# A change to a kernel

A Trainium2 kernel in raw Bass. Each change is traced through the code before it is run; then its result is given, and at the end why.

## The inputs

From the reference program:

~~~python
kernel_name = 'mk_hybrid_d1_jaxref_r8_54b01c'
~~~

The reference program's inputs, by name, type and shape:

~~~text
L0_attn_a_x: float32 [16, 256, 128]
L0_attn_a_Wq: float32 [128, 128]
L0_attn_a_bq: float32 [128]
L0_attn_a_Wk: float32 [128, 128]
L0_attn_a_bk: float32 [128]
L0_attn_a_Wv: float32 [128, 128]
L0_attn_a_bv: float32 [128]
L0_attn_a_Wo: float32 [128, 128]
L0_attn_a_bo: float32 [128]
L0_attn_b_w_attn: float32 [128, 384]
L0_attn_b_b_attn: float32 [384]
L0_attn_b_w_proj: float32 [128, 128]
L0_attn_b_b_proj: float32 [128]
L0_ffn_w_gate: int32 [384, 128]
L0_ffn_w_up: int32 [384, 128]
L0_ffn_w_down: int32 [128, 384]
~~~

## The kernel

This version passes the check below. Parts that the changes do not touch are left out, as marked.

~~~python
from contextlib import ExitStack
import concourse.bass as bass
from concourse import mybir
import numpy as np
F32 = mybir.dt.float32
BF16 = mybir.dt.bfloat16
F32R = mybir.dt.float32r
I32 = mybir.dt.int32
ALU = mybir.AluOpType
ACT = mybir.ActivationFunctionType
AX = mybir.AxisListType
B, T, D, H = 16, 256, 128, 16
HD = D // H
P = 128
TT = T // P
HIDDEN = 384
NC_H = HIDDEN // P
EPS = 1e-5
SCALE = float(np.float32(1.0) / np.sqrt(np.float32(HD)))
STACKS = 4
PARTS = 3
STACK = PARTS * PARTS * HD
SHIFTED = STACK + PARTS
MASK_ROWS = 53
MASKED = SHIFTED + MASK_ROWS
REST = P - 2 * MASK_ROWS
MASK_PIECES = ((0, 48), (48, MASK_ROWS))
NEG = -1.0e30
BISECTIONS = 28
W_SCALE = float(np.float32(1.0 / 127.0))
Q = 4
SEM = 16
ITEMS = 2 * B
V_ROW = 544
NEAR = 3
GROUPS = 3
WA = dict(q=0, qs=128, k=256, ks=384, bq=512, bqs=513, bk=514, bks=515, v=516, o=644, bvc=772, bo=900)
WA_COLS = 1028
WB = dict(q=0, k=128, v=256, o=384, bq=512, bk=513, bv=514, bvc=642, bo=770)
WB_COLS = 898
CC = dict(ident=0, cos=128, sin=384, invk=640, seg=896)
CC_COLS = 1152
CO = dict(mask=0, maskT=128, key_rows=256, query_rows=512)
CO_COLS = 768
ONCE = dict(set_v=-14, ones=-31, bulk=-22, sum_bias=20, fold_bias=22, cast_masks=24, cast_weights=40)
X_REST = {-22: (3, 5), 1: (5, 8), 27: (8, 12), 43: (12, 16)}
WARM_UP = 24
SPARE = {-16: 46, -10: 10}
SPARE_SCORES = 3
SPARE_END = 29
def x_piece(n):
    return sum(first <= n for first, end in X_REST.values()) - 1
SPLIT = ITEMS - 2
TAIL_SPARE = {16 * (ITEMS - 1) + 55: 8, 16 * (ITEMS - 1) + 62: 6}
def wide(n):
    return n == ITEMS - 1
def act_probs(n, j):
    return n * H + j + 1 if n < SPLIT else SPLIT * H + (n - SPLIT) * (H // 2) + j // 2 + 1
def dve_probs(n, j):
    return (n - SPLIT) * (H // 2) + (j + 1) // 2
class Places:
    pass
def allocate(nc, ctx):
    m = Places()
    def sb(name, shape, dt=F32):
        return ctx.enter_context(nc.sbuf_tensor(name, shape, dt))
# ... lines 67 to 99 left out
    m.f_rstd = sb("f_rstd", [P, TT])
# ... lines 101 to 107 left out
    m.ts = sb("rope_sin_terms", [P, 2, T])
# ... lines 109 to 121 left out
    m.xb = sb("x_plus_bias", [P, TT, D])
# ... lines 123 to 130 left out
    m.t1 = sb("up_tanh", [P, 3, T])
    m.hid = sb("hidden", [P, NC_H, T])
    m.z_max, m.low, m.width, m.mid, m.z_sum = (sb(n, [P, TT]) for n in ("z_max", "low", "width", "mid", "z_sum"))
    m.z_rows, m.z_work = m.tc, m.ts
    m.banks = ctx.enter_context(nc.psum_tensor("banks", [P, 8, 512], F32))
    m.passed = {e.engine: ctx.enter_context(nc.semaphore(f"passed_{n}"))
                for n, e in (("sp", nc.sync), ("pool", nc.gpsimd), ("dve", nc.vector), ("act", nc.scalar), ("pe", nc.tensor))}
    return m
def v_windows(v, tt):
    return v[:, tt, 0:32 * H].rearrange("p (h c) -> p h c", c=32)
def v_soft(v, tt, first):
    halves = v[:, tt, 0:528].rearrange("p (g x) -> p g x", g=2)[:, :, 0:256]
    return halves.rearrange("p g (e c) -> p g e c", c=32)[:, :, :, first:first + HD]
def v_plain(v, tt):
    groups = v[:, tt, 0:V_ROW].rearrange("p (g x) -> p g x", g=Q)[:, :, 0:128]
    return groups.rearrange("p g (i c) -> p g i c", c=32)[:, :, :, 0:HD]
def is_soft(n):
    return n < B
def wait(eng, s, value):
    if value > 0:
        eng.wait_ge(s, value)
FIRST_STEP = -32
LAST_STEP = 16 * (ITEMS - 1) + 96
AT = dict(a_bn=-29, a_aggr=-28, a_rstd=-27, a_norm=-24, xT=-23, q=-21, k=-18, v=-17,
          cos_q=-21, sin_q=-21, cos_k=-18, sin_k=-18, take_v=-13,
          split_q=-18, split_k=-16, store_q=-15, store_k=-12, load_q=-12, load_k=-8,
          tau=16, shift_split_soft=17, shift_split_plain=18, excess=20, shift=23, load_shift=24,
          pass2=30, pv=36, pv_pairs=40, take_out=49, store_out=50, load_out=53, invert=57, store_rden=57, load_rden=60,
          xb=66, normalise=65, proj=71, residual=72, f_bn=72, f_aggr=73, f_rstd=75, f_norm=76,
          fxT=78, gu0=82, gu1=84, gu2=86, up0=83, up1=84, up2=87, hid0=85, hid1=87, hid2=89,
          down=91, f_residual=92, store_x=92)
PLAIN = dict(a_bn=-30, a_norm=-25, v=-16, take_v=-14, store_k=-13, load_q=-13, shift_split_plain=20, shift=22,
             load_shift=23, load_rden=61, xb=67, f_aggr=72, up1=85, hid1=89, down=92)
LATE = ("xb", "proj", "residual", "f_bn", "f_aggr", "f_rstd", "f_norm", "fxT", "gu0", "gu1", "gu2", "up0", "up1", "up2",
        "hid0", "hid1", "hid2", "down", "f_residual", "store_x")
EARLIER_LAST = ("xb", "proj", "residual", "f_bn", "f_aggr", "f_rstd", "f_norm")
SECOND = dict(a_bn=-17, a_aggr=-17, a_rstd=-17, a_norm=-16, xT=-15, q=-14, cos_q=-14, sin_q=-14,
              k=-13, cos_k=-13, sin_k=-13, v=-10, take_v=-9, split_q=-13, split_k=-12, store_q=-7, load_q=-5,
              store_k=-5, load_k=-2)
def turn(n, what):
    if n == 1 and what in SECOND:
        return SECOND[what]
    nearer = min(16, 4 * (n - B + 1)) if n >= B and what in LATE else 0
    if n == ITEMS - 1 and what in EARLIER_LAST:
        nearer = 20
    at = AT[what] if is_soft(n) else PLAIN.get(what, AT[what])
    return 16 * n + at - nearer
TURNS = {what: {turn(n, what): n for n in range(ITEMS)} for what in AT}
def due(step, what):
    return TURNS[what].get(step)
def spare_products(step):
    if step in SPARE:
        return SPARE[step]
    return SPARE_SCORES if 0 <= step < SPARE_END and not any(dense_uses(step)) else 0
DENSE_USES = ("q", "k", "v", "fxT", "shift", "gu0", "gu1", "gu2", "xT", "down", "proj")
DENSE_BANKS = (5, 6, 7)
def dense_uses(step):
    for use in DENSE_USES:
        n = due(step, use)
        if n is not None and (use != "k" or is_soft(n)):
            yield use, n
def number_dense_uses():
    order = [u for step in range(FIRST_STEP, LAST_STEP) for u in dense_uses(step)]
    return {u: divmod(i, len(DENSE_BANKS)) for i, u in enumerate(order)}
def q_steps(n):
    return 4 * min(n, B) + 3 * max(n - B, 0)
def wait_apart(m, eng, s, value):
    if not isinstance(value, int):
        eng.wait_ge(s, value)
        eng.sem_inc(m.passed[eng.engine], 1)
    elif value > 0:
        eng.wait_ge(s, value)
class Programs:
    pass
def general_programs(nc, ctx, m, io):
    def sem(name):
        return ctx.enter_context(nc.semaphore(f"g_{name}"))
# ... lines 208 to 234 left out
    f_rstd = sem("f_rstd")
# ... lines 236 to 245 left out
    q_image = nc.dram_tensor("g_q_image", [5, P, T], BF16, kind="Internal").ap()
    k_image = nc.dram_tensor("g_k_image", [PARTS, P, T], BF16, kind="Internal").ap()
# ... lines 248 to 261 left out
    USES = ("xT", "q", "v", "shift", "proj")
    def used(b, use):
        return b * len(USES) + USES.index(use)
    def tile(x, b, tt):
        return x[:, bass.ds(b * TT + tt, 1), :].rearrange("p o d -> p (o d)")
    def batches(eng, batch):
        batch(0)
        with eng.Fori(1, B) as b:
            batch(b)
# ... lines 271 to 291 left out
    def pool_program(pool):
        def split(b, which):
            step, done, store, each = ((q_step, q_split, q_stored, 2 * SEM), (k_step, k_split, k_stored, SEM))[which]
            qk = m.qk[:, which, :]
            wait_apart(m, pool, dense_free, used(b, "q") + 1)
            wait_apart(m, pool, store, b * each)
            pool.tensor_copy(m.parts[:, 0, which, :], qk).then_inc(step, 1)
            wait_apart(m, pool, step, b * 3 + 1)
            pool.tensor_tensor(qk, qk, m.parts[:, 0, which, :], ALU.subtract).then_inc(step, 1)
            wait_apart(m, pool, step, b * 3 + 2)
            pool.tensor_copy(m.parts[:, 1, which, :], qk).then_inc(step, 1)
            wait_apart(m, pool, step, b * 3 + 3)
            pool.tensor_tensor(m.parts[:, 2, which, :], qk, m.parts[:, 1, which, :], ALU.subtract).then_inc(done, 1)
        def batch(b):
# ... lines 306 to 328 left out
            wait_apart(m, pool, f_eps, b + 1)
            pool.tensor_tensor(m.f_rstd[:, :], m.f_ve[:, :], m.neghalf[:, 0:TT], ALU.pow).then_inc(f_rstd, 1)
        batches(pool, batch)
    def dve_program(dve):
        def bisect_head(b, h):
# ... lines 334 to 376 left out
            if h == 0:
                wait_apart(m, dve, shift_split, b)
            dve.tensor_scalar(m.nm[:, 0, h, :], m.z_sum[:, :], -1.0, None, ALU.mult).then_inc(reduced, 1)
        def batch(b):
            for tt in range(TT):
# ... lines 382 to 386 left out
            for tt in range(TT):
                dve.tensor_scalar(m.a_xhat[:, tt, :], tile(m.x, b, tt), m.a_mv[:, tt, 0:1], m.a_rstd[:, tt:tt + 1],
                                  ALU.subtract, ALU.mult).then_inc(xhat_ready, 1)
            wait_apart(m, dve, dense_full, used(b, "q") + 1)
            dve.tensor_scalar(m.qk[:, 0, :], dense[:, 0:T], w[:, at["bq"]:at["bq"] + 1], SCALE, ALU.add, ALU.mult)
# ... lines 392 to 400 left out
            for h in range(H):
                bisect_head(b, h)
            wait_apart(m, dve, dense_full, used(b, "proj") + 1)
            wait_apart(m, dve, xb_ready, b * TT + TT)
            dve.tensor_tensor(m.x2[:, bass.ds(b * TT, TT), :], dense[:, 0:TT * D].rearrange("p (q d) -> p q d", q=TT),
                              m.xb[:, :, :], ALU.add).then_inc(dense_free, 1)
            wait_apart(m, dve, dense_free, (b + 1) * len(USES))
            for tt in range(TT):
                dve.bn_stats(m.f_stats[:, tt, :], tile(m.x2, b, tt)).then_inc(f_stats, 1)
            wait_apart(m, dve, f_stats, b * TT + TT)
            for tt in range(TT):
                dve.bn_aggr(m.f_mv[:, tt, :], m.f_stats[:, tt, :]).then_inc(f_var, 1)
            wait_apart(m, dve, f_rstd, b + 1)
            for tt in range(TT):
                dve.tensor_scalar(m.f_xhat[:, tt, :], tile(m.x2, b, tt), m.f_mv[:, tt, 0:1], m.f_rstd[:, tt:tt + 1],
                                  ALU.subtract, ALU.mult).then_inc(f_xhat, 1)
            for c in range(NC_H):
                wait_apart(m, dve, f_gate_read, b * NC_H + (c + 1))
                dve.scalar_tensor_tensor(m.t1[:, 0, :], m.th[:, 0, :], 1.0, gate_up_bank[:, T:2 * T], ALU.add,
                                         ALU.mult).then_inc(f_times, 1)
                wait_apart(m, dve, f_times, b * NC_H + (c + 1))
                dve.tensor_tensor(m.hid[:, c, :], m.t1[:, 0, :], m.g05[:, 0, :], ALU.mult).then_inc(f_hidden, 1)
            wait_apart(m, dve, f_down, b + 1)
            dve.tensor_tensor(m.x2[:, bass.ds(b * TT, TT), :], turn_bank[:, 0:TT * D].rearrange("p (q d) -> p q d", q=TT),
                              m.x2[:, bass.ds(b * TT, TT), :], ALU.add).then_inc(f_done, 1)
        batches(dve, batch)
    def act_program(act):
        def batch(b):
# ... lines 429 to 442 left out
            for c in range(NC_H):
                wait_apart(m, act, f_gate_up, b * NC_H + (c + 1))
                act.activation(m.th[:, 0, :], gate_up_bank[:, 0:T], ACT.Tanh, scale=0.5)
                act.activation(m.g05[:, 0, :], gate_up_bank[:, 0:T], ACT.Copy, scale=0.5).then_inc(f_gate_read, 1)
        batches(act, batch)
    def pe_program(pe):
        def batch(b):
# ... lines 450 to 503 left out
            wait_apart(m, pe, ot_ready, b + 1)
            wait_apart(m, pe, dense_free, used(b, "proj"))
            for tt in range(TT):
                ins = pe.matmul(dense[:, tt * D:(tt + 1) * D], m.ob[:, 0, tt * P:(tt + 1) * P], w[:, at["o"]:at["o"] + D],
# ... lines 508 to 514 left out
            for c in range(NC_H):
                wait_apart(m, pe, f_hidden, b * NC_H + c)
                pe.matmul(gate_up_bank[:, 0:T], gate_w[:, c * P:(c + 1) * P], m.f_xT[:, :], start=True, stop=True)
                pe.matmul(gate_up_bank[:, T:2 * T], up_w[:, c * P:(c + 1) * P], m.f_xT[:, :], start=True, stop=True)\
                  .then_inc(f_gate_up, 1)
            wait_apart(m, pe, f_hidden, b * NC_H + NC_H)
            for tt in range(TT):
                for c in range(NC_H):
# ... lines 523 to 533 left out
def main_phase(nc, ctx, m, io):
    def sem(name):
        return ctx.enter_context(nc.semaphore(name))
# ... lines 537 to 568 left out
    f_rstd = sem("f_rstd")
# ... lines 570 to 582 left out
    first_q_loaded = sem("first_q_loaded")
    first_k_loaded = sem("first_k_loaded")
    scores_ready = sem("scores_ready")
    reduced = sem("reduced")
    tau_step = sem("tau_step")
    excess_ready = sem("excess_ready")
    shift_step = sem("shift_step")
    shift_split = sem("shift_split")
    shift_rows = sem("shift_rows")
    shifted_ready = sem("shifted_ready")
    probs_ready = sem("probs_ready")
    odd_probs_ready = sem("odd_probs_ready")
    pv_done = sem("pv_done")
    ot_ready = sem("ot_ready")
    ot_stored = sem("ot_stored")
    oc_loaded = sem("oc_loaded")
    den_loaded = sem("den_loaded")
    rden_ready = sem("rden_ready")
    rden_stored = sem("rden_stored")
    rden_loaded = sem("rden_loaded")
    ocn_ready = sem("ocn_ready")
    xb_ready = sem("xb_ready")
    gate_read = sem("gate_read")
    hid_ready = sem("hid_ready")
    out_stored = sem("out_stored")
    flag_step = sem("flag_step")
    counted = sem("counted")
    main_done = sem("main_done")
    q_image = nc.dram_tensor("q_image", [5, P, T], BF16, kind="Internal").ap()
    k_image = nc.dram_tensor("k_image", [PARTS, P, T], BF16, kind="Internal").ap()
    o_image = nc.dram_tensor("o_image", [2, Q, 4, HD, T], F32, kind="Internal").ap()
    r_image = nc.dram_tensor("r_image", [H, T], F32, kind="Internal").ap()
    q_rows = q_image.rearrange("s (d h) t -> (s d) h t", h=H)
    k_rows = k_image.rearrange("s (d h) t -> (s d) h t", h=H)
    x_d = io["x"].rearrange("b (t p) d -> p (b t) d", p=P)
    out_d = io["out"].rearrange("b (t p) d -> p (b t) d", p=P)
    ident = m.cc[:, CC["ident"]:CC["ident"] + P]
    score_banks = m.banks[:, 0:2, :]
    shifted_banks = m.banks[:, 2:4, :]
    out_bank = m.banks[:, 4, :]
    def shifted_bank(n, j):
        if wide(n) and j % 4 >= 2:
            return score_banks[:, j % 2, :]
        return shifted_banks[:, j % 2, :]
    gate_w, up_w = (m.w_gate_up[:, n * HIDDEN:(n + 1) * HIDDEN] for n in range(2))
    down_w = m.wf[:, 2 * HIDDEN:3 * HIDDEN]
    place = number_dense_uses()
    def bank(use, n):
        return m.banks[:, DENSE_BANKS[place[use, n][1]], :]
    def wait_filled(eng, use, n):
        turn, i = place[use, n]
        eng.wait_ge(full[i], turn + 1)
    def wait_freed(eng, use, n):
        turn, i = place[use, n]
        eng.wait_ge(freed[i], turn + 1)
    def wait_for_turn(eng, use, n):
        turn, i = place[use, n]
        wait(eng, freed[i], turn)
    def fills(ins, use, n):
        ins.then_inc(full[place[use, n][1]], 1)
    def frees(ins, use, n):
        ins.then_inc(freed[place[use, n][1]], 1)
    def q_loads(n):
        return 3 * n + max(n - B, 0)
    def weights(n):
        return (m.wa, WA) if is_soft(n) else (m.wb, WB)
    def tiles(x, n):
        b = n % B
        return x[:, b * TT:(b + 1) * TT, :]
    def home(n):
        return m.x if is_soft(n) else m.x2
    general = general_programs(nc, ctx, m, io)
    with nc.Block() as block:
        @block.sync
        def _(sp):
            def store_q(n):
                sp.wait_ge(q_split, n + 1)
                wait(sp, q_loaded, q_loads(n) * SEM)
                if n == 1:
                    sp.wait_ge(first_q_loaded, PARTS * SEM)
                sp.dma_start(q_image[0:3].rearrange("s p t -> p s t"), m.parts[:, :, 0, :]).then_inc(q_stored, SEM)
                sp.dma_start(q_image[3:5].rearrange("s p t -> p s t"), m.parts[:, 0:2, 0, :]).then_inc(q_stored, SEM)
            def store_k(n):
                sp.wait_ge(k_split, n + 1)
                wait(sp, k_loaded, n * (3 * SEM))
                if n == 1:
                    sp.wait_ge(first_k_loaded, PARTS * SEM)
                sp.dma_start(k_image.rearrange("s p t -> p s t"), m.parts[:, :, 1, :]).then_inc(k_stored, SEM)
            def load_q(n):
                r = n % STACKS
                sp.wait_ge(q_stored, (n + 1) * (2 * SEM))
                wait(sp, shifted_ready, (n - STACKS + 1) * H)
                first, last, loaded = (0, H // 2, first_q_loaded) if n == 0 else (0, H, q_loaded)
                for rep in range(PARTS):
                    rows = slice(rep * PARTS * HD, (rep + 1) * PARTS * HD)
                    sp.dma_start(m.qs[r][rows, first:last, :], q_rows[rep * HD:(rep + PARTS) * HD, first:last])\
                      .then_inc(loaded, SEM)
                if not is_soft(n):
                    sp.dma_start(m.qs[r][STACK:SHIFTED, :, :], m.zero_rows[:, :]).then_inc(q_loaded, SEM)
            def load_k(n):
                r = n % STACKS
                sp.wait_ge(k_stored, (n + 1) * SEM)
                wait(sp, shifted_ready, (n - STACKS + 1) * H)
                first, last, loaded = (0, H // 2, first_k_loaded) if n == 0 else (0, H, k_loaded)
                for rep in range(PARTS):
                    rows = slice(rep * PARTS * HD, (rep + 1) * PARTS * HD)
                    sp.dma_start(m.ks[r][rows, first:last, :], k_rows[0:PARTS * HD, first:last]).then_inc(loaded, SEM)
            def load_other_heads():
                for rep in range(PARTS):
                    rows = slice(rep * PARTS * HD, (rep + 1) * PARTS * HD)
                    sp.dma_start(m.qs[0][rows, H // 2:H, :], q_rows[rep * HD:(rep + PARTS) * HD, H // 2:H])\
                      .then_inc(q_loaded, SEM)
                for rep in range(PARTS):
                    rows = slice(rep * PARTS * HD, (rep + 1) * PARTS * HD)
                    sp.dma_start(m.ks[0][rows, H // 2:H, :], k_rows[0:PARTS * HD, H // 2:H]).then_inc(k_loaded, SEM)
            def load_shift(n):
                wait_freed(sp, "shift", n)
                sp.dma_start(m.qs[n % STACKS][STACK:SHIFTED, :, :], m.nmT[:, :]).then_inc(shift_rows, SEM)
            def store_out(n):
                sp.wait_ge(ot_ready, n + 1)
                wait(sp, oc_loaded, n * (2 * SEM))
                wait(sp, den_loaded, n * (2 * SEM))
                for g in range(2):
                    sp.dma_start(o_image[g].rearrange("i c d t -> (i c d) t"), m.ot[:, g, :])\
                      .then_inc(ot_stored, SEM)
            def load_out(n):
                sp.wait_ge(ot_stored, (n + 1) * (2 * SEM))
                wait(sp, rden_ready, n)
                for c in range(2):
                    src = o_image[:, :, 2 + c, 0, :].rearrange("g i (s t) -> (g i) s t", t=32)
                    sp.dma_start(m.den[64 * c:64 * c + 64, :], src).then_inc(den_loaded, SEM)
                wait(sp, ocn_ready, n)
                for c in range(2):
                    src = o_image[:, :, c, :, :].rearrange("g i d t -> (g i) d t")
                    sp.dma_start(m.oc[64 * c:64 * c + 64, :], src).then_inc(oc_loaded, SEM)
            def store_rden(n):
                sp.wait_ge(rden_ready, n + 1)
                wait(sp, rden_loaded, n * SEM)
                sp.dma_start(r_image.rearrange("h (s t) -> (h s) t", t=32), m.rden_c[:, :]).then_inc(rden_stored, SEM)
            def load_rden(n):
                sp.wait_ge(rden_stored, (n + 1) * SEM)
                wait(sp, ocn_ready, n)
                src = r_image.rearrange("h (o t) -> h o t", o=1).broadcast_to((H, HD, T))
                sp.dma_start(m.rden[:, :], src).then_inc(rden_loaded, SEM)
            def store_x(n):
                wait_freed(sp, "down", n)
                sp.dma_start(tiles(out_d, n), tiles(m.x2, n)).then_inc(out_stored, SEM)
            sp.dma_start(m.x[:, 0:TT, :], x_d[:, 0:TT, :]).then_inc(x_loaded, SEM)
# ... lines 731 to 769 left out
        def _(pool):
            def rstd_a(n):
                pool.wait_ge(a_var, n * TT + TT)
                pool.tensor_scalar(m.a_neg[:, :], m.a_mv[:, :, 0], -1.0, None, ALU.mult).then_inc(a_rstd, 1)
                pool.wait_ge(a_eps, n + 1)
                wait(pool, a_xhat, n * TT)
                pool.tensor_tensor(m.a_rstd[:, :], m.a_ve[:, :], m.neghalf[:, 0:TT], ALU.pow).then_inc(a_rstd, 1)
                pool.wait_ge(a_rstd, 2 * n + 2)
                pool.tensor_tensor(m.a_bias[:, :], m.a_neg[:, :], m.a_rstd[:, :], ALU.mult).then_inc(a_bias, 1)
            def rstd_f(n):
                pool.wait_ge(f_var, n * TT + TT)
                pool.tensor_scalar(m.f_neg[:, :], m.f_mv[:, :, 0], -1.0, None, ALU.mult).then_inc(f_rstd, 1)
                pool.wait_ge(f_eps, n + 1)
                wait(pool, f_xhat, n * TT)
                pool.tensor_tensor(m.f_rstd[:, :], m.f_ve[:, :], m.neghalf[:, 0:TT], ALU.pow).then_inc(f_rstd, 1)
                pool.wait_ge(f_rstd, 2 * n + 2)
                pool.tensor_tensor(m.f_bias[:, :], m.f_neg[:, :], m.f_rstd[:, :], ALU.mult).then_inc(f_bias, 1)
            def split(n, which):
                step, done, stored, each = ((q_step, q_split, q_stored, 2 * SEM), (k_step, k_split, k_stored, SEM))[which]
# ... lines 789 to 792 left out
                if is_soft(n):
                    pool.tensor_tensor(qk, m.tc[:, which, :], m.ts[:, which, :], ALU.add).then_inc(step, 1)
                    base += 1
                    pool.wait_ge(step, base)
# ... lines 797 to 820 left out
            def note_excess(n):
                pool.wait_ge(tau_step, (n - B) * 3 + 3)
                pool.tensor_tensor(m.excess[:, n - B, :, :], m.z8[:, n % 2, :, :, 7], m.nm[:, n % STACKS, :, :], ALU.add)\
                    .then_inc(excess_ready, 1)
            def add_bias(n):
                if n == 0:
                    pool.wait_ge(bias_ready, 2)
                else:
                    wait_freed(pool, "proj", n - 1)
                kind = 0 if is_soft(n) else 1
                for tt in range(TT):
                    pool.tensor_tensor(m.xb[:, tt, :], tiles(m.x, n)[:, tt, :], m.bias[:, kind, :], ALU.add)\
                        .then_inc(xb_ready, 1)
            def normalise(n):
                pool.wait_ge(oc_loaded, (n + 1) * (2 * SEM))
                pool.wait_ge(rden_loaded, (n + 1) * SEM)
                if n > 0:
                    wait_filled(pool, "proj", n - 1)
                pool.tensor_tensor(m.ocn[:, :], m.oc[:, :], m.rden[:, :], ALU.mult).then_inc(ocn_ready, 1)
            def hidden(n, c):
                wait_freed(pool, f"gu{c}", n)
                if n > 0:
                    wait_filled(pool, "down", n - 1)
                k = (n * NC_H + c) % 3
                pool.tensor_tensor(m.hid[:, c, :], m.t1[:, k, :], m.g05[:, k, :], ALU.mult).then_inc(hid_ready, 1)
            def clear_v(n):
                pool.wait_ge(pv_done, (n - STACKS + 1) * Q)
                pool.memset(m.v[n % STACKS][:, :, :], 0.0).then_inc(v_cleared, 1)
            def set_v(r):
                pool.memset(m.v[r][:, :, :], 0.0).then_inc(v_set, 1)
                pool.wait_ge(v_set, 2 * r + 1)
                for tt in range(TT):
                    ins = pool.memset(v_soft(m.v[r], tt, 16), 1.0)
                ins.then_inc(v_set, 1)
# ... lines 855 to 893 left out
        def _(dve):
            def stats_a(n):
                if n == 0:
                    dve.wait_ge(x_loaded, SEM)
                elif n < NEAR:
                    dve.wait_ge(x_near_loaded, SEM)
                elif is_soft(n):
                    dve.wait_ge(x_rest_loaded[x_piece(n)], SEM)
                else:
                    wait_freed(dve, "down", n - B)
                for tt in range(TT):
                    dve.bn_stats(m.a_stats[:, tt, :], tiles(m.x, n)[:, tt, :]).then_inc(a_stats, 1)
            def aggregate_a(n):
                wait(dve, a_bias, n)
                dve.wait_ge(a_stats, n * TT + TT)
                for tt in range(TT):
                    dve.bn_aggr(m.a_mv[:, tt, :], m.a_stats[:, tt, :]).then_inc(a_var, 1)
                dve.wait_ge(a_var, n * TT + TT)
                dve.tensor_scalar(m.a_ve[:, :], m.a_mv[:, :, 1], EPS, None, ALU.add).then_inc(a_eps, 1)
            def stats_f(n):
                wait_freed(dve, "proj", n)
                for tt in range(TT):
                    dve.bn_stats(m.f_stats[:, tt, :], tiles(home(n), n)[:, tt, :]).then_inc(f_stats, 1)
            def aggregate_f(n):
                wait(dve, f_bias, n)
                dve.wait_ge(f_stats, n * TT + TT)
                for tt in range(TT):
                    dve.bn_aggr(m.f_mv[:, tt, :], m.f_stats[:, tt, :]).then_inc(f_var, 1)
                dve.wait_ge(f_var, n * TT + TT)
                dve.tensor_scalar(m.f_ve[:, :], m.f_mv[:, :, 1], EPS, None, ALU.add).then_inc(f_eps, 1)
            def rope_cos(n, which, use):
                wait(dve, (q_split, k_split)[which], n)
                if n == 0:
                    dve.wait_ge(rope_loaded, SEM)
                    dve.wait_ge(wqk_loaded, SEM)
                wait_filled(dve, use, n)
                bias = WA["b" + use]
                dve.scalar_tensor_tensor(m.tc[:, which, :], bank(use, n)[:, 0:T], m.wa[:, bias:bias + 1],
                                         m.cc[:, CC["cos"]:CC["cos"] + T], ALU.add, ALU.mult)
            def rope_sin(n, which, use):
                wait_filled(dve, use, n)
                bias = WA["b" + use + "s"]
                frees(dve.scalar_tensor_tensor(m.ts[:, which, :], bank(use, n)[:, T:2 * T], m.wa[:, bias:bias + 1],
                                               m.cc[:, CC["sin"]:CC["sin"] + T], ALU.add, ALU.mult), use, n)
            def split_first_k():
                qk = m.qk[:, 1, :]
                high, middle, low = (m.parts[:, s, 1, :] for s in range(PARTS))
                wait_freed(dve, "k", 0)
                dve.tensor_tensor(qk, m.tc[:, 1, :], m.ts[:, 1, :], ALU.add).then_inc(k_step, 1)
                dve.wait_ge(k_step, 1)
                dve.tensor_copy(high, qk).then_inc(k_step, 1)
# ... lines 945 to 950 left out
            def reduce_head(n, h):
                dve.wait_ge(scores_ready, n * H + (h + 1))
                scores = score_banks[:, h % 2, :]
                if is_soft(n):
                    dve.tensor_reduce(m.nm[:, n % STACKS, h, :], scores.rearrange("p (q k) -> p q k", q=TT), AX.X,
                                      ALU.max, negate=True).then_inc(reduced, 1)
                else:
                    if h == 0:
                        wait(dve, excess_ready, n - B - 1)
                    dve.max(m.z8[:, n % 2, h, 0, :], scores[:, 0:P])
                    dve.max(m.z8[:, n % 2, h, 1, :], scores[:, P:P + T]).then_inc(reduced, 1)
            def odd_probs(n, j):
                g, i = divmod(j, Q)
                wait(dve, pv_done, n * Q + g + 1 - GROUPS)
                dve.wait_ge(shifted_ready, n * H + j + 1)
                dve.tensor_scalar(m.pt[:, (n * Q + g) % GROUPS, i, 0:T + P], shifted_bank(n, j)[:, 0:T + P], 0.0, None,
                                  ALU.max).then_inc(odd_probs_ready, 1)
            def last_hidden(n, c):
                wait_freed(dve, f"gu{c}", n)
                wait_filled(dve, "down", n - 1)
                k = (n * NC_H + c) % 3
                dve.scalar_tensor_tensor(m.hid[:, c, :], bank(f"gu{c}", n)[:, 0:T], 0.5 * W_SCALE * W_SCALE, m.t1[:, k, :],
                                         ALU.mult, ALU.mult).then_inc(hid_ready, 1)
            def tau(n):
                b = n - B
                z = m.z8[:, n % 2, :, :, :].rearrange("p h q k -> p (h q k)")
                cs = m.cs[:, :, :, :].rearrange("p h q k -> p (h q k)")
                c = m.cs[:, :, :, :].rearrange("p h q k -> p (h q) k")
                dve.wait_ge(reduced, (n + 1) * H)
                dve.tensor_tensor_scan(cs, m.cc[:, CC["seg"]:CC["seg"] + 256], z, 0.0, ALU.mult,
                                       ALU.add).then_inc(tau_step, 1)
                dve.wait_ge(tau_step, b * 3 + 1)
                dve.scalar_tensor_tensor(cs, cs, -1.0, m.cc[:, CC["invk"]:CC["invk"] + 256], ALU.add,
                                         ALU.mult).then_inc(tau_step, 1)
                dve.wait_ge(tau_step, b * 3 + 2)
                dve.tensor_reduce(m.nm[:, n % STACKS, :, :].rearrange("p h q -> p (h q)"), c, AX.X, ALU.max,
                                  negate=True).then_inc(tau_step, 1)
            def invert(n):
                dve.wait_ge(den_loaded, (n + 1) * (2 * SEM))
                wait(dve, rden_stored, n * SEM)
                dve.reciprocal(m.rden_c[:, :], m.den[:, :]).then_inc(rden_ready, 1)
            def residual(n):
                wait_filled(dve, "proj", n)
                dve.wait_ge(xb_ready, n * TT + TT)
                frees(dve.tensor_tensor(tiles(home(n), n), bank("proj", n)[:, 0:TT * D].rearrange("p (q d) -> p q d", q=TT),
                                        m.xb[:, :, :], ALU.add), "proj", n)
            def take_fx_low(n):
                dve.wait_ge(f_high, n + 1)
                if n > 0:
                    wait_filled(dve, "gu2", n - 1)
                frees(dve.tensor_tensor(m.f_low[:, :], bank("fxT", n)[:, 0:T], m.f_high[:, :].bitcast(F32), ALU.subtract),
                      "fxT", n)
            def up_times(n, c):
                use = f"gu{c}"
                turn = n * NC_H + c
                dve.wait_ge(gate_read, turn + 1)
                wait(dve, hid_ready, turn - 2)
                frees(dve.scalar_tensor_tensor(m.t1[:, turn % 3, :], m.th[:, turn % 3, :], 1.0, bank(use, n)[:, T:2 * T],
                                               ALU.add, ALU.mult), use, n)
            def residual_f(n):
                wait_filled(dve, "down", n)
                x = tiles(home(n), n)
                frees(dve.tensor_tensor(x, bank("down", n)[:, 0:TT * D].rearrange("p (q d) -> p q d", q=TT), x, ALU.add),
                      "down", n)
            def cast_masks():
                dve.wait_ge(masks_loaded, 2 * SEM)
                dve.tensor_copy(m.mask_b[:, :], m.co[:, CO["mask"]:CO["mask"] + P])
                dve.tensor_copy(m.maskT_b[:, :], m.co[:, CO["maskT"]:CO["maskT"] + P]).then_inc(casts, 1)
                dve.wait_ge(wb_loaded, SEM)
                dve.tensor_scalar(m.bq_scaled[:, :], m.wb[:, WB["bq"]:WB["bq"] + 1], SCALE, None,
                                  ALU.mult).then_inc(bq_ready, 1)
            def cast_weights():
                for which, name in enumerate(("key_rows", "query_rows")):
                    dve.tensor_copy(m.mask_rows[:, which, :], m.co[0:MASK_ROWS, CO[name]:CO[name] + T])\
                       .then_inc(mask_rows_cast, 1)
                dve.wait_ge(wf_loaded, SEM)
                dve.tensor_copy(m.w_gate_up[:, :], m.wf_int[:, 0:2 * HIDDEN]).then_inc(dequantised, 1)
                dve.tensor_scalar(m.wf[:, :], m.wf_int[:, :], W_SCALE, None, ALU.mult).then_inc(dequantised, 1)
            def fold_bias():
                dve.wait_ge(bias_summed, 1)
                dve.tensor_tensor(m.bias[:, 0, :], out_bank[:, 0:D], m.wa[:, WA["bo"]:WA["bo"] + D],
                                  ALU.add).then_inc(bias_ready, 1)
                dve.tensor_tensor(m.bias[:, 1, :], out_bank[:, D:2 * D], m.wb[:, WB["bo"]:WB["bo"] + D],
                                  ALU.add).then_inc(bias_ready, 1)
            for step in range(FIRST_STEP, LAST_STEP):
# ... lines 1036 to 1069 left out
                if (n := due(step, "a_aggr")) is not None:
                    aggregate_a(n)
                if (n := due(step, "fxT")) is not None:
                    take_fx_low(n)
                for c in range(NC_H):
                    if (n := due(step, f"up{c}")) is not None:
                        up_times(n, c)
                        if n == ITEMS - 1:
                            last_hidden(n, c)
                if (n := due(step, "f_residual")) is not None:
                    residual_f(n)
                n, j = divmod(step - AT["pass2"], H)
                if SPLIT <= n < ITEMS and j % 2 == 1:
                    odd_probs(n, j)
                if step == 16 * ITEMS + 50:
                    dve.wait_ge(excess_ready, B)
                    dve.tensor_reduce(m.flag[:, :], m.excess[:, :, :, :], AX.XYZ, ALU.max).then_inc(flag_step, 1)
                    dve.wait_ge(flag_step, 1)
                    dve.tensor_scalar(m.flag[:, :], m.flag[:, :], 0.0, None, ALU.is_gt).then_inc(flag_step, 1)
                    dve.wait_ge(counted, 1)
                    dve.tensor_scalar(m.redo[:, :], m.banks[0:1, 0, 0:1], 1.0, None, ALU.min).then_inc(flag_step, 1)
            dve.wait_ge(flag_step, 3)
            redo = dve.value_load(m.redo[0:1, 0:1], min_val=0, max_val=1)
            with dve.If(redo > 0):
                dve.wait_ge(main_done, 1)
                general.dve(dve)
        @block.scalar
        def _(act):
            def take_xT(n):
                wait_filled(act, "xT", n)
                if n > 0:
                    wait_filled(act, "v", n - 1)
                frees(act.copy(m.a_xT[:, :], bank("xT", n)[:, 0:T]), "xT", n)
            def take_qk(n):
                wait(act, q_split, n)
                wait(act, k_split, n)
                if n == B:
                    act.wait_ge(bq_ready, 1)
                wait_filled(act, "q", n)
                act.activation(m.qk[:, 0, :], bank("q", n)[:, 0:T], ACT.Identity, bias=m.bq_scaled[:, :], scale=SCALE)
                frees(act.activation(m.qk[:, 1, :], bank("q", n)[:, T:2 * T], ACT.Identity,
                                     bias=m.wb[:, WB["bk"]:WB["bk"] + 1], scale=1.0), "q", n)
            def norm_a(n):
                act.wait_ge(a_bias, n + 1)
                if n > 0:
                    wait_filled(act, "xT", n - 1)
                for tt in range(TT):
                    act.activation(m.a_xhat[:, tt, :], tiles(m.x, n)[:, tt, :], ACT.Identity, bias=m.a_bias[:, tt:tt + 1],
                                   scale=m.a_rstd[:, tt:tt + 1]).then_inc(a_xhat, 1)
            def norm_f(n):
                act.wait_ge(f_bias, n + 1)
                if n > 0:
                    wait_filled(act, "fxT", n - 1)
                for tt in range(TT):
                    act.activation(m.f_xhat[:, tt, :], tiles(home(n), n)[:, tt, :], ACT.Identity, bias=m.f_bias[:, tt:tt + 1],
                                   scale=m.f_rstd[:, tt:tt + 1]).then_inc(f_xhat, 1)
            def take_v(n):
                wait(act, pv_done, (n - STACKS + 1) * Q)
# ... lines 1128 to 1140 left out
            def take_shift(n):
                wait(act, shift_rows, n * SEM)
                wait_filled(act, "shift", n)
                rows = bank("shift", n)[0:PARTS * H, :].bitcast(BF16)
                frees(act.copy(m.nmT[:, :], rows[:, 0:T]), "shift", n)
            def probs(n, j):
                g, i = divmod(j, Q)
                wait(act, pv_done, n * Q + g + 1 - GROUPS)
                act.wait_ge(shifted_ready, n * H + j + 1)
                size = 2 * T if is_soft(n) else T + P
                act.activation(m.pt[:, (n * Q + g) % GROUPS, i, 0:size], shifted_bank(n, j)[:, 0:size],
                               ACT.Exp if is_soft(n) else ACT.Relu,
                               scale=SCALE if is_soft(n) else 1.0).then_inc(probs_ready, 1)
            def take_out(n):
                act.wait_ge(pv_done, n * Q + Q)
                if is_soft(n):
                    wait(act, ot_stored, n * (2 * SEM))
                    act.copy(m.ot[:, :, :], out_bank.rearrange("p (g t) -> p g t", g=2)).then_inc(ot_ready, 1)
                else:
                    if n >= B + 2:
                        wait_filled(act, "proj", n - 2)
                    act.copy(m.ob[:, n % 2, :], out_bank[:, 0:T]).then_inc(ot_ready, 1)
            def take_fxT(n):
                wait_filled(act, "fxT", n)
                if n > 0:
                    wait_filled(act, "gu2", n - 1)
                act.copy(m.f_high[:, :], bank("fxT", n)[:, 0:T]).then_inc(f_high, 1)
            def gate(n, c):
                turn = n * NC_H + c
                wait(act, hid_ready, turn - 2)
                wait_filled(act, f"gu{c}", n)
                src = bank(f"gu{c}", n)[:, 0:T]
                ins = act.activation(m.th[:, turn % 3, :], src, ACT.Tanh, scale=0.5 * W_SCALE)
                if n < ITEMS - 1:
                    ins = act.activation(m.g05[:, turn % 3, :], src, ACT.Copy, scale=0.5 * W_SCALE * W_SCALE)
                ins.then_inc(gate_read, 1)
            def load_mask_rows(r, which):
                stack = (m.ks, m.qs)[which][r]
                act.wait_ge(mask_rows_cast, 2)
                for first, end in MASK_PIECES:
                    rows = m.mask_rows[first:end, which, :].rearrange("c (o t) -> c o t", o=1)
                    act.dma_start(stack[SHIFTED + first:SHIFTED + end, :, :], rows.broadcast_to((end - first, H, T)))\
                      .then_inc(mask_rows_loaded, SEM)
            def load_weights():
                act.dma_start(m.wb[:, :], io["wb"]).then_inc(wb_loaded, SEM)
                act.dma_start(m.cc[:, CC["invk"]:], io["consts"][:, CC["invk"]:CC_COLS]).then_inc(masks_loaded, SEM)
                act.dma_start(m.co[:, :], io["consts"][:, CC_COLS:]).then_inc(masks_loaded, SEM)
                act.dma_start(m.wf_int[:, :], io["wf"]).then_inc(wf_loaded, SEM)
# ... lines 1189 to 1226 left out
        def _(pe):
            def transpose_x(n):
                pe.wait_ge(a_xhat, n * TT + TT)
                if n == 0:
                    pe.wait_ge(ident_loaded, SEM)
                wait_for_turn(pe, "xT", n)
                for tt in range(TT):
                    ins = pe.transpose(bank("xT", n)[:, tt * P:(tt + 1) * P], m.a_xhat[:, tt, :], ident)
                fills(ins, "xT", n)
# ... lines 1236 to 1249 left out
            def project_v(n):
                w, at = weights(n)
                if n == 0:
                    pe.wait_ge(wvo_loaded, SEM)
                wait_for_turn(pe, "v", n)
                for tt in range(TT):
                    ins = pe.matmul(bank("v", n)[:, tt * D:(tt + 1) * D], m.a_xT[:, tt * P:(tt + 1) * P],
                                    w[:, at["v"]:at["v"] + D], start=True, stop=True)
                fills(ins, "v", n)
            def transpose_shift(n):
                pe.wait_ge(shift_split, n + 1)
                wait_for_turn(pe, "shift", n)
                rows = bank("shift", n)[0:PARTS * H, :].bitcast(BF16)
                for qt in range(TT):
                    ins = pe.transpose(rows[:, qt * P:(qt + 1) * P],
                                       m.nm_parts[:, qt, :, :].rearrange("p s h -> p (s h)"), m.ident_b[:, :])
                fills(ins, "shift", n)
            def project_out(n):
                w, at = weights(n)
                if is_soft(n):
                    pe.wait_ge(ocn_ready, n + 1)
                else:
                    pe.wait_ge(ot_ready, n + 1)
                src = m.ocn if is_soft(n) else m.ob[:, n % 2, :]
                wait_for_turn(pe, "proj", n)
                for tt in range(TT):
                    ins = pe.matmul(bank("proj", n)[:, tt * D:(tt + 1) * D], src[:, tt * P:(tt + 1) * P],
                                    w[:, at["o"]:at["o"] + D], start=True, stop=True)
                fills(ins, "proj", n)
            def transpose_fx(n):
                pe.wait_ge(f_xhat, n * TT + TT)
                wait_for_turn(pe, "fxT", n)
                for tt in range(TT):
                    ins = pe.transpose(bank("fxT", n)[:, tt * P:(tt + 1) * P], m.f_xhat[:, tt, :], ident)
                fills(ins, "fxT", n)
            def gate_and_up(n, c):
                use = f"gu{c}"
                if n == 0:
                    pe.wait_ge(dequantised, 2)
                if c == 0:
                    wait_freed(pe, "fxT", n)
                wait_for_turn(pe, use, n)
                for at, w in ((0, gate_w), (T, up_w)):
                    out = bank(use, n)[:, at:at + T]
                    pe.matmul(out, w[:, c * P:(c + 1) * P], m.f_high[:, :], start=True, stop=False)
                    ins = pe.matmul(out, w[:, c * P:(c + 1) * P], m.f_low[:, :], start=False, stop=True)
                fills(ins, use, n)
            def down(n):
                pe.wait_ge(hid_ready, n * NC_H + NC_H)
                wait_for_turn(pe, "down", n)
                for tt in range(TT):
                    for c in range(NC_H):
                        ins = pe.matmul(bank("down", n)[:, tt * D:(tt + 1) * D], m.hid[:, c, tt * P:(tt + 1) * P],
                                        down_w[:, c * D:(c + 1) * D], start=(c == 0), stop=(c == NC_H - 1))
                fills(ins, "down", n)
            def last_down(n):
                wait_for_turn(pe, "down", n)
                for c in range(NC_H):
                    pe.wait_ge(hid_ready, n * NC_H + c + 1)
                    for tt in range(TT):
                        ins = pe.matmul(bank("down", n)[:, tt * D:(tt + 1) * D], m.hid[:, c, tt * P:(tt + 1) * P],
                                        down_w[:, c * D:(c + 1) * D], start=(c == 0 and tt == 0), stop=(c == NC_H - 1),
                                        skip_group_check=True)
                fills(ins, "down", n)
            def blocks(scores, size):
                return scores.rearrange("p (t x) -> p t x", t=TT)[:, :, 0:size]
            def twice(mask, size):
                return mask[:, 0:size].rearrange("p (o k) -> p o k", o=1).broadcast_to((P, TT, size))
            def pass1(n, h):
                r = n % STACKS
                qs, ks = m.qs[r], m.ks[r]
                if n == 0 and h == 0:
                    pe.wait_ge(first_q_loaded, PARTS * SEM)
# ... lines 1323 to 1344 left out
            def pass2(n, j):
# ... lines 1346 to 1351 left out
                if wide(n) and j >= 2:
                    if j < 4:
                        pe.wait_ge(reduced, ITEMS * H)
                    elif j % 2 == 0:
                        pe.wait_ge(probs_ready, act_probs(n, j - 4))
# ... lines 1357 to 1378 left out
            def pv(n, g):
                pe.wait_ge(probs_ready, act_probs(n, Q * g + Q - 1))
                if n >= SPLIT:
                    pe.wait_ge(odd_probs_ready, dve_probs(n, Q * g + Q - 1))
                if g == 0:
                    wait(pe, ot_ready, n)
                v = m.v[n % STACKS]
                for kt in range(TT):
                    skip = 0 if is_soft(n) else kt * P
                    at = (g % 2) * T if is_soft(n) else 0
                    for i in range(Q):
                        ins = pe.matmul(out_bank[32 * i:32 * i + 32, at + skip:at + T],
                                        v_windows(v, kt)[:, Q * g + i, :],
                                        m.pt[:, (n * Q + g) % GROUPS, i, kt * T:(kt + 1) * T - skip],
                                        start=(g == 0 and kt == 0), stop=(kt == TT - 1), skip_group_check=True)
                ins.then_inc(pv_done, 1)
            def spare():
                pe.matmul(shifted_banks[:, 1, 0:T], m.ident_b[:, :], twice(m.ident_b, P), start=True, stop=True)
            def sum_bias():
                pe.wait_ge(wvo_loaded, SEM)
                pe.matmul(out_bank[:, 0:D], m.wa[:, WA["bvc"]:WA["bvc"] + D], m.wa[:, WA["o"]:WA["o"] + D],
                          start=True, stop=True)
                pe.wait_ge(wb_loaded, SEM)
                pe.matmul(out_bank[:, D:2 * D], m.wb[:, WB["bvc"]:WB["bvc"] + D], m.wb[:, WB["o"]:WB["o"] + D],
                          start=True, stop=True).then_inc(bias_summed, 1)
# ... lines 1404 to 1407 left out
            for step in range(FIRST_STEP, LAST_STEP):
# ... lines 1409 to 1436 left out
                n, j = divmod(step - AT["pass2"], H)
                if 0 <= n < ITEMS:
                    pass2(n, j)
                n, g = divmod(step - AT["pv"], H)
                if 0 <= n < B and g % Q == 0:
                    if n == 0 and g == 0:
                        pe.wait_ge(bias_ready, 2)
                    pv(n, g // Q)
                n, g = divmod(step - AT["pv_pairs"], H)
                if B <= n < ITEMS and g % (2 * Q) == 0:
                    pv(n, g // Q)
                    pv(n, g // Q + 1)
                for i in range(TAIL_SPARE.get(step, 0)):
                    spare()
                if step == 16 * ITEMS + 50:
                    pe.wait_ge(flag_step, 2)
                    pe.matmul(m.banks[0:1, 0, 0:1], m.flag[:, :], m.one_col[:, :], start=True, stop=True)                      .then_inc(counted, 1)
            pe.wait_ge(flag_step, 3)
            redo = pe.value_load(m.redo[0:1, 0:1], min_val=0, max_val=1)
            with pe.If(redo > 0):
                pe.wait_ge(main_done, 1)
                general.pe(pe)
def stack_kernel(nc, io):
    with ExitStack() as ctx:
        m = allocate(nc, ctx)
        main_phase(nc, ctx, m, io)
def causal_rows():
    f32 = np.float32
    keys, queries = np.zeros((MASK_ROWS, P), f32), np.zeros((MASK_ROWS, P), f32)
    for row in range(MASK_ROWS):
        first = REST + 2 * row
        keys[row, first], keys[row, first + 1] = f32(2.0 ** -43), f32(2.0 ** 43)
        queries[row, 0:first] = f32(-2.0 ** 83)
        queries[row, first] = f32(-2.0 ** -3)
    return keys, queries
def shape_constants():
# ... lines 1473 to 1486 left out
    c[:, CC["invk"]:CC["invk"] + 256] = np.tile(f32(1.0) / np.arange(1, 9, dtype=f32), 32)
    key_rows, query_rows = causal_rows()
    once[0:MASK_ROWS, CO["key_rows"]:CO["key_rows"] + T] = np.tile(key_rows, TT)
    once[0:MASK_ROWS, CO["query_rows"]:CO["query_rows"] + T] = np.tile(query_rows, TT)
    c[:, CC["seg"]:CC["seg"] + 256] = np.tile(np.arange(8) > 0, 32)
    return c
def kernel(**inputs):
# ... lines 1494 to 1500 left out
    def spread(v):
        return np.broadcast_to(v, (P, D))
    def columns(v):
        return np.broadcast_to(v[:, None], (P, D))
# ... lines 1505 to 1520 left out
    io = {n: nc.dram_tensor(n + "_in", v.shape, mybir.dt.from_np(v.dtype), kind="ExternalInput").ap()
          for n, v in arrays.items()}
    io["out"] = nc.dram_tensor("out_0", (B, T, D), F32, kind="ExternalOutput").ap()
# ... lines 1524 to 1527 left out
~~~

## The check

Each version is built for the chip and then run in the instruction-level simulator with its race detector on. The run must end, and the outputs must be finite and agree with the reference within bounds. A version can fail by a data race, a semaphore race, a deadlock, NaN or inf, wrong values, a read of memory that it has not written, or a refusal by the build. The simulator fills memory that was never written with NaN and refuses most reads of bytes that still belong to an earlier tile.

## Change 1, to the kernel above

~~~diff
--- before.py
+++ after.py
@@ -51,7 +51,7 @@
 def x_piece(n):
     return sum(first <= n for first, end in X_REST.values()) - 1
 SPLIT = ITEMS - 2
-TAIL_SPARE = {16 * (ITEMS - 1) + 55: 8, 16 * (ITEMS - 1) + 62: 6}
+TAIL_SPARE = {16 * (ITEMS - 1) + 55: 16, 16 * (ITEMS - 1) + 59: 6}
 def wide(n):
     return n == ITEMS - 1
 def act_probs(n, j):
@@ -163,7 +163,9 @@
              load_shift=23, load_rden=61, xb=67, f_aggr=72, up1=85, hid1=89, down=92)
 LATE = ("xb", "proj", "residual", "f_bn", "f_aggr", "f_rstd", "f_norm", "fxT", "gu0", "gu1", "gu2", "up0", "up1", "up2",
         "hid0", "hid1", "hid2", "down", "f_residual", "store_x")
-EARLIER_LAST = ("xb", "proj", "residual", "f_bn", "f_aggr", "f_rstd", "f_norm")
+EARLIER_LAST = ("xb", "proj", "residual", "f_bn", "f_aggr", "f_rstd", "f_norm", "fxT")
+LATER_LAST_BUT_ONE = ("hid0", "down", "f_residual", "store_x")
+FLAG = {"found": 16 * (ITEMS - 1) + 49, "counted": 16 * (ITEMS - 1) + 54, "noted": 16 * (ITEMS - 1) + 58}
 SECOND = dict(a_bn=-17, a_aggr=-17, a_rstd=-17, a_norm=-16, xT=-15, q=-14, cos_q=-14, sin_q=-14,
               k=-13, cos_k=-13, sin_k=-13, v=-10, take_v=-9, split_q=-13, split_k=-12, store_q=-7, load_q=-5,
               store_k=-5, load_k=-2)
@@ -172,7 +174,9 @@
         return SECOND[what]
     nearer = min(16, 4 * (n - B + 1)) if n >= B and what in LATE else 0
     if n == ITEMS - 1 and what in EARLIER_LAST:
-        nearer = 20
+        nearer = 19 if what == "fxT" else 21
+    if n == ITEMS - 2 and what in LATER_LAST_BUT_ONE:
+        nearer = 14 if what == "hid0" else 5
     at = AT[what] if is_soft(n) else PLAIN.get(what, AT[what])
     return 16 * n + at - nearer
 TURNS = {what: {turn(n, what): n for n in range(ITEMS)} for what in AT}
@@ -626,6 +630,7 @@
         return shifted_banks[:, j % 2, :]
     gate_w, up_w = (m.w_gate_up[:, n * HIDDEN:(n + 1) * HIDDEN] for n in range(2))
     down_w = m.wf[:, 2 * HIDDEN:3 * HIDDEN]
+    last_rows = (m.tc[:, 0, :], m.tc[:, 1, :], m.ts[:, 0, :])
     place = number_dense_uses()
     def bank(use, n):
         return m.banks[:, DENSE_BANKS[place[use, n][1]], :]
@@ -967,9 +972,8 @@
                                   ALU.max).then_inc(odd_probs_ready, 1)
             def last_hidden(n, c):
                 wait_freed(dve, f"gu{c}", n)
-                wait_filled(dve, "down", n - 1)
                 k = (n * NC_H + c) % 3
-                dve.scalar_tensor_tensor(m.hid[:, c, :], bank(f"gu{c}", n)[:, 0:T], 0.5 * W_SCALE * W_SCALE, m.t1[:, k, :],
+                dve.scalar_tensor_tensor(last_rows[c], bank(f"gu{c}", n)[:, 0:T], 0.5 * W_SCALE * W_SCALE, m.t1[:, k, :],
                                          ALU.mult, ALU.mult).then_inc(hid_ready, 1)
             def tau(n):
                 b = n - B
@@ -1081,11 +1085,12 @@
                 n, j = divmod(step - AT["pass2"], H)
                 if SPLIT <= n < ITEMS and j % 2 == 1:
                     odd_probs(n, j)
-                if step == 16 * ITEMS + 50:
+                if step == FLAG["found"]:
                     dve.wait_ge(excess_ready, B)
                     dve.tensor_reduce(m.flag[:, :], m.excess[:, :, :, :], AX.XYZ, ALU.max).then_inc(flag_step, 1)
                     dve.wait_ge(flag_step, 1)
                     dve.tensor_scalar(m.flag[:, :], m.flag[:, :], 0.0, None, ALU.is_gt).then_inc(flag_step, 1)
+                if step == FLAG["noted"]:
                     dve.wait_ge(counted, 1)
                     dve.tensor_scalar(m.redo[:, :], m.banks[0:1, 0, 0:1], 1.0, None, ALU.min).then_inc(flag_step, 1)
             dve.wait_ge(flag_step, 3)
@@ -1307,7 +1312,7 @@
                 for c in range(NC_H):
                     pe.wait_ge(hid_ready, n * NC_H + c + 1)
                     for tt in range(TT):
-                        ins = pe.matmul(bank("down", n)[:, tt * D:(tt + 1) * D], m.hid[:, c, tt * P:(tt + 1) * P],
+                        ins = pe.matmul(bank("down", n)[:, tt * D:(tt + 1) * D], last_rows[c][:, tt * P:(tt + 1) * P],
                                         down_w[:, c * D:(c + 1) * D], start=(c == 0 and tt == 0), stop=(c == NC_H - 1),
                                         skip_group_check=True)
                 fills(ins, "down", n)
@@ -1448,7 +1453,7 @@
                     pv(n, g // Q + 1)
                 for i in range(TAIL_SPARE.get(step, 0)):
                     spare()
-                if step == 16 * ITEMS + 50:
+                if step == FLAG["counted"]:
                     pe.wait_ge(flag_step, 2)
                     pe.matmul(m.banks[0:1, 0, 0:1], m.flag[:, :], m.one_col[:, :], start=True, stop=True)                      .then_inc(counted, 1)
             pe.wait_ge(flag_step, 3)
~~~

### Trace

**Step 1. The diff, hunk by hunk.**
- `TAIL_SPARE`: 16 spare products at step 551 (was 8) and 6 at 555 (was 558). They write PSUM bank 3.
- `EARLIER_LAST` gains `fxT`; `LATER_LAST_BUT_ONE` and `FLAG` are new, with flag steps 545, 550 and 554.
- `turn`: moves item 31's early late-uses, and item 30's `hid0`, `down`, `f_residual`, `store_x`. It feeds `number_dense_uses`, hence banks 5–7 and the `full`/`freed` counts.
- `last_rows`: views of `m.tc` and `m.ts`.
- `last_hidden`: loses `wait_filled(dve, "down", n - 1)` and writes `last_rows[c]` instead of `m.hid`.
- The DVE flag block is split over two steps.
- `last_down` reads `last_rows[c]`.
- The PE count product moves from 562 to 550.

**Step 2. Spare products.** Do they overwrite bank 3 while a probability is still being read? For item 31, PE issues `pv(31, 3)` at step 496+40+8 = 544, after waiting `probs_ready` and `odd_probs_ready` for j = 15. All reads of banks 0–3 for the final item therefore precede step 551. Closed by the two waits at the head of `pv`.

**Step 3. Flag.** Is bank 0 free at step 550? `shifted_bank` puts j = 2, 6, 10, 14 of item 31 in bank 0, read by ACT. The same `pv` wait covers them, so the count product follows. DVE at 545 waits `excess_ready` 16, supplied by Pool's `note_excess(31)` at 516. PE waits `flag_step` 2; DVE at 554 waits `counted` 1. The chain is acyclic, and the flag increments keep one order on DVE.

**Step 4. New turns.** Item 31 has base 496:
- `xb` 542, `proj` 546, `residual`/`f_bn`/`f_aggr` 547, `f_rstd` 550, `f_norm` 551, `fxT` 496+78-19 = 555.
- `gu0` 562, `gu1` 564, `gu2` 566; `up0` 563, `up1` 565, `up2` 567; `down` 496+92-16 = 572.

Item 30 has base 480:
- `proj` 535, `fxT` 542, `gu0` 546, `gu1` 548, `gu2` 550.
- `hid0` 480+85-14 = 551, `hid1` and `hid2` 553.
- `down` 480+92-5 = 567 (it was 556), `f_residual` 567.

**Step 5. Bank rotation.** Call the three dense banks a, b, c, starting from `down` 29 (540) in a. The order is then:
- `fxT`30 b, `gu0`30 c, `proj`31 a, `gu1`30 b, `gu2`30 c.
- `fxT`31 a, `gu0`31 b, `gu1`31 c, `gu2`31 a, `down`30 b, `down`31 c.

At 546 the tuple lists `gu0` before `proj`. The PE emission order within that step is left out, and is not guessed at.

Under the old turns `down`30 preceded `fxT`31, and `down`31 was the third use after `gu0`31. Now `down`30 is the third use after `gu0`31, and `down`31 the third after `gu1`31.

**Step 6. Is a gate bank still read after it is freed?** Yes. `up_times(31, 0)` frees `gu0` with `frees(dve.scalar_tensor_tensor(...), use, n)`. The next DVE work, `last_hidden(31, 0)`, waits on that same free. It then reads `bank(f"gu{c}", n)[:, 0:T]`, which is bank b. The read lies beyond what `freed` protects, so any reuse of bank b needs another order.

The next user of b is `down(30)`. Its waits are `pe.wait_ge(hid_ready, n * NC_H + NC_H)`, that is 93, and `wait_for_turn(pe, "down", n)`, met by the free from `up_times(31, 0)`. Pool's three increments for item 30 bring `hid_ready` to 93 without `last_hidden(31, 0)`, whose own increment would normally be the 94th.

PE's earlier work, `gate_and_up(31, 1)` and `(31, 2)`, waits on `gu2`30 and `fxT`31 being freed. Neither follows `last_hidden(31, 0)`.

So `down(30)` writes columns 0 to 255 of bank b while DVE may be reading those same columns. Both sides are released by one increment of `freed`, which makes actual overlap plausible. The Trainium skill's PSUM page says that a TensorE write and a VectorE read on one bank and quadrant at once are a collision, not an arbitrated access. The suspicion stands as a fault.

**Step 7. Was this covered before?** Previously `down`31 took `gu0`31's bank, and `last_down` waited `hid_ready` 94 before its first product. That wait came after the read by `last_hidden(31, 0)`. With the new rotation `last_down` takes `gu1`31's bank c. Its first product still waits only `hid_ready` 94 and the free by `up_times(31, 1)`; `last_hidden(31, 1)` supplies 95 in the normal count. A second unordered PSUM write and read of the same kind follows.

**Step 8. The removed wait and `hid_ready`.** Formerly DVE waited for `down`30 to be filled, and that PE work had waited for 93. Now `up_times(31, 0)` has turn 93 and requires only 91. Pool's `hidden(30, 1)` and `hidden(30, 2)` may be outstanding when `last_hidden(31, 0)` increments.

With 91 present, DVE can raise it to 92. `up_times(31, 1)`, waiting for 92, may then pass on DVE's own count. It overwrites `t1` slot 1, which `hidden(30, 1)` reads. Its own increment could even help meet PE's 93. This is a semaphore race as well. It needs Pool, scheduled at 553, to lag until DVE's 563, whereas step 6 needs no lag.

**Step 9. `last_rows`.** Who else touches `tc` and `ts`? In the main phase the printed writers are `rope_cos` and `rope_sin`, for soft items, and the readers are the splits, finished long before item 31; `take_qk` waits on `q_split` and `k_split`. Writer and reader in the tail are joined by `hid_ready` in `last_down`. `ts` is `[P, 2, T]` fp32 as printed; the line for `tc` is left out. The general program uses them only after `main_done`. No separate fault shows here.

**Step 10. Deadlock.** `down(30)` needs `up_times(31, 0)`, at DVE 563, before `residual_f(30)` at 567. DVE runs `up_times(31, 2)` and `last_hidden(31, 2)` before `residual_f(30)` in that step. None of them waits for `down`30 any more. No cycle appears.

**Step 11. Weighing.** The certain fault is the missing order between `down(30)`'s write and `last_hidden(31, 0)`'s read in one PSUM bank, repeated between `last_down` and `last_hidden(31, 1)`. The `hid_ready` ambiguity ranks second, because Pool normally supplies its increments earlier, though a detector could report it first. The forecast is a failure by data race in PSUM.

Verdict before the run: it fails with a data race (chance of passing: 6 in 100).

### Result

The version failed with a semaphore race.

~~~text
SemaphoreRace: DVE (I-5887) increments semaphore 181:hid_ready from 93 to 94 and is not ordered after PE (I-17665)'s wait for it >= 93, which can be met by Pool (I-2947) (incremented it to 92), Pool (I-2950) (incremented it to 93) and also by Pool (I-2947) (incremented it to 92) and this update: on hardware the wait may pass after either.
~~~

## Trying a fix

Step 8: after the removed `wait_filled`, DVE I-5887 (93 to 94) follows neither PE's `>= 93` nor Pool I-2947 and I-2950. `last_hidden` must first wait for 93. Steps 6 and 7 hold: `down(30)` needs 94, the first `last_down` product 95, before overwriting banks being read.

~~~diff
--- before.py
+++ after.py
@@ -973,4 +973,5 @@
             def last_hidden(n, c):
                 wait_freed(dve, f"gu{c}", n)
+                dve.wait_ge(hid_ready, n * NC_H + c)
                 k = (n * NC_H + c) % 3
                 dve.scalar_tensor_tensor(last_rows[c], bank(f"gu{c}", n)[:, 0:T], 0.5 * W_SCALE * W_SCALE, m.t1[:, k, :],
@@ -1301,5 +1302,5 @@
                 fills(ins, use, n)
             def down(n):
-                pe.wait_ge(hid_ready, n * NC_H + NC_H)
+                pe.wait_ge(hid_ready, n * NC_H + NC_H + (n == ITEMS - 2))
                 wait_for_turn(pe, "down", n)
                 for tt in range(TT):
@@ -1311,5 +1312,5 @@
                 wait_for_turn(pe, "down", n)
                 for c in range(NC_H):
-                    pe.wait_ge(hid_ready, n * NC_H + c + 1)
+                    pe.wait_ge(hid_ready, n * NC_H + max(c + 1, 2))
                     for tt in range(TT):
                         ins = pe.matmul(bank("down", n)[:, tt * D:(tt + 1) * D], last_rows[c][:, tt * P:(tt + 1) * P],
~~~

Every DVE increment now follows the counts below it, so no `hid_ready` wait is ambiguous. Count 94 orders the `gu0` read before `down(30)`, and 95 the `gu1` read before `last_down`. DVE supplies both before it waits for `down(30)` in `residual_f(30)`, and Pool's 93 depends only on earlier work, so no cycle appears. The risk left is the omitted dispatch lines and the declaration of `tc`. Chance of passing: 87 in 100.

The patched version passed the check.

The run confirms the three waits together, in simulation and not on a chip. They cure the count race and order the PSUM reads, though the two PE waits were not proven alone. "`last_hidden` must first wait for 93" is too strong: a semaphore of its own for DVE would also do. The added wait gives up overlap of `last_hidden(31, 0)` with Pool's last `hidden` products of item 30. The change otherwise stays.

## Why change 1 failed

The rule behind the message: an increment that a wait does not count must be ordered after that wait, or after the increments that it counts. The removed `wait_filled(dve, "down", n - 1)` gave the first order; the patch gives the second. A chip can be harmed: if Pool lags, `down(30)` reads `m.hid[:, 2]` before it is written. Not run on a chip.

The trace in hindsight. Step 8 found the removed wait and the shared count, but step 11 ranked it second "because Pool normally supplies its increments earlier". The checker needs no lag: it reported the race although Pool had already supplied its counts in that run. What mattered was order, and the printed lines give DVE only the wait for 91. Step 8 also says "Its own increment could even help" after naming `up_times(31, 1)`, which increments only `freed`; the increment that matters is that of `last_hidden(31, 0)`.

Steps 6 and 7 hold on recount. No run reported those two PSUM hazards, and the patched version has a wait for each, so its pass does not show that either would have been reported. Step 10's lack of a cycle fits the run of the patched version.

To carry over. When a change removes a wait in front of an increment on a semaphore shared by two engines, check that the increment is still ordered after every wait for a lower count, or after the increments that such a wait counts, however early the other engine usually is.
